# A change to a kernel

A Trainium2 kernel in raw Bass. Each change is traced through the code before it is run; then its result is given, and at the end why.

## The inputs

From the reference program:

~~~python
kernel_name = 'mk_perceiver_d2_seqx_r2_e4c3b0'
~~~

The reference program's inputs, by name, type and shape:

~~~text
x: float32 [1, 512, 512]
ctx_1024: float32 [1, 8192, 512]
mask_BxS2_bk0: bool [1, 8192]
mask_Bx1xSxS2_ik1: int32 [1, 1, 512, 8192]
L0_xattn_Wq: float32 [512, 512]
L0_xattn_bq: float32 [512]
L0_xattn_Wkv: float32 [1024, 512]
L0_xattn_bkv: float32 [1024]
L0_xattn_qn_w: float32 [32]
L0_xattn_qn_b: float32 [32]
L0_xattn_kn_w: float32 [32]
L0_xattn_kn_b: float32 [32]
L0_xattn_Wo: float32 [512, 512]
L0_xattn_bo: float32 [512]
L0_attn_w_qkv: float32 [512, 1536]
L0_attn_b_qkv: float32 [1536]
L0_attn_w_out: float32 [512, 512]
L0_attn_b_out: float32 [512]
L0_ffn_router: float32 [512, 8]
L0_ffn_W1: float32 [8, 512, 2048]
L0_ffn_W2: float32 [8, 2048, 512]
L1_xattn_Wq: float32 [512, 512]
L1_xattn_bq: float32 [512]
L1_xattn_Wk: float32 [512, 512]
L1_xattn_bk: float32 [512]
L1_xattn_Wv: float32 [512, 512]
L1_xattn_bv: float32 [512]
L1_xattn_Wo: float32 [512, 512]
L1_xattn_bo: float32 [512]
L1_attn_cantor_coords: float32 [1024]
L1_attn_Wq: float32 [512, 512]
L1_attn_Wk: float32 [512, 512]
L1_attn_Wv: float32 [512, 512]
L1_attn_Wo: float32 [512, 512]
L1_attn_bo: float32 [512]
L1_ffn_Wg: float32 [512, 8]
L1_ffn_W1: float32 [8, 512, 1024]
L1_ffn_W2: float32 [8, 1024, 512]
~~~

## The kernel

This version passes the check below. Parts that the changes do not touch are left out, as marked.

~~~python
from contextlib import ExitStack
import numpy as np
import concourse.bass as bass
from concourse import mybir
F32 = mybir.dt.float32
BF16 = mybir.dt.bfloat16
I32 = mybir.dt.int32
U8 = mybir.dt.uint8
ALU = mybir.AluOpType
ACT = mybir.ActivationFunctionType
AX = mybir.AxisListType
P = 128
D = 512
T = 512
NQ = T // P
DC = D // P
H = 16
HD = D // H
G = P // HD
S2 = 8192
KB = 512
NB = S2 // KB
KT_ = KB // P
E = 8
NR = 15
# ... lines 26 to 29 left out
NP = 4
BIAS_PARTS = (1, 3)
VEC = ["L0x_bq", "L0x_bk", "L0x_bv", "L0a_bq", "L0a_bk", "L0a_bv", "L1x_bq", "L1x_bk", "L1x_bv", "zero",
       "qn_w", "qn_b", "kn_w", "kn_b"]
C_N0, C_L0, C_N1, C_L1, C_NR, C_E, C_M = 0, 1, 32, 33, 64, 65, 81
# ... lines 35 to 65 left out
def in_parts(a):
    bf = mybir.dt.np(BF16)
    parts = []
    for _ in range(3):
        parts.append(a.astype(bf))
        a = a - parts[-1].astype(np.float32)
    return np.stack(parts, axis=-3)
class Attention:
    def __init__(self, name, wq, wk, wv, wo, bo, fixed=None, count=None, norm=False, row_mask=False,
                 keys_begun=False, lists=None, first=False):
        self.name, self.wq, self.wk, self.wv, self.wo, self.bo = name, wq, wk, wv, wo, bo
        self.fixed = fixed
        self.count = count
        self.norm = norm
        self.row_mask = row_mask
        self.keys_begun = keys_begun
        self.lists = lists
        self.first = first
        self.keys_of, self.queries_of = [(0, KB)] * NQ, [(0, T)] * KT_
        if fixed is not None:
            self.keys_of = [(max(0, P * q - WINDOW) if fixed else P * q, min(KB, P * q + P + WINDOW) if fixed else KB)
                            for q in range(NQ)]
            self.queries_of = [(max(0, P * k - WINDOW) if fixed else 0, min(T, P * k + P + WINDOW) if fixed else P * k + P)
                               for k in range(KT_)]
        self.order = list(range(KT_))[::-1] if fixed == 0 else list(range(KT_))
        self.bq, self.bk, self.bv = [f"{name}_b{x}" if name != "L1a" else "zero" for x in "qkv"]
class Chip:
    pass
# ... lines 94 to 107 left out
def raise_all(nc, m):
    raises, m.raises = m.raises, []
    if not raises:
        return
    for j, (sem, amount) in enumerate(raises):
        (nc.gpsimd, nc.sync, nc.vector)[j % 3].sem_inc(sem, amount)
    nc.all_engine_barrier()
# ... lines 115 to 132 left out
def active_blocks(nc, m, tag, count):
    weights_loaded, vectors_loaded, x_loaded = m.sem(tag + "_wk"), m.sem(tag + "_vectors"), m.sem(tag + "_x")
    steps_done, products_done, loaded = m.sem(tag + "_dve"), m.sem(tag + "_pe"), m.sem(tag + "_loaded")
    F, POS, LST = m.small[0:NB, 80:81], m.small[0:NB, 82:83], m.small[0:NB, 84:84 + NB]
    class Parts:
        listed, listed_at = steps_done, 10
        weights, vectors, x = weights_loaded, vectors_loaded, x_loaded
# ... lines 140 to 149 left out
        def vector(dve):
            v = nc.vector
            v.memset(m.CTL[:, :], 0).then_inc(steps_done, 1)
            v.memset(m.MINUS1[:, :], -1.0).then_inc(steps_done, 1)
            dve.wait_ge(loaded, 32)
            v.tensor_copy(m.IDB[:, :], m.ident[:, :]).then_inc(steps_done, 1)
            v.tensor_reduce(F, m.KM[0:NB, 0:KB], AX.X, ALU.max).then_inc(steps_done, 1)
            v.memset(m.ONEB[:, :], 1.0).then_inc(steps_done, 1)
            v.tensor_copy(m.PICK[:, :], m.pick.to_broadcast([P, P])).then_inc(steps_done, 1)
            dve.wait_ge(steps_done, 6)
            v.tensor_scalar(F, F, 0.0, None, ALU.is_gt).then_inc(steps_done, 1)
            dve.wait_ge(products_done, 1)
            v.tensor_copy(POS, m.bank[2][0:NB, 0:1]).then_inc(steps_done, 1)
            dve.wait_ge(steps_done, 8)
            v.tensor_scalar(LST, m.ramp[0:NB, 1:NB + 1], POS, F, ALU.is_equal, ALU.mult).then_inc(steps_done, 1)
            dve.wait_ge(products_done, 2)
            v.tensor_copy(m.CTL[0:1, count:count + 1 + NB], m.bank[3][0:1, 0:1 + NB]).then_inc(steps_done, 1)
            dve.wait_ge(steps_done, 10)
        @staticmethod
        def tensor(pe):
            t = nc.tensor
            pe.wait_ge(loaded, 32)
            pe.wait_ge(steps_done, 7)
            t.matmul(m.bank[2][0:NB, 0:1], m.upto[0:NB, 0:NB], F, start=True, stop=True).then_inc(products_done, 1)
            pe.wait_ge(steps_done, 9)
            t.matmul(m.bank[3][0:1, 0:1], m.ones[0:NB, 0:1], F, start=True, stop=True)
            t.matmul(m.bank[3][0:1, 1:1 + NB], m.index[0:NB, 0:1], LST, start=True, stop=True).then_inc(products_done, 1)
    return Parts
def unmasked_blocks(nc, m, tag, unmasked, count):
    steps_done, products_done = m.sem(tag + "_dve"), m.sem(tag + "_pe")
    F, POS, LST, RF = m.small[0:NB, 80:81], m.small[0:NB, 82:83], m.small[0:NB, 84:84 + NB], m.small[:, 116:120]
    class Parts:
        listed, listed_at = steps_done, 12
# ... lines 183 to 206 left out
        def tensor(pe):
            t = nc.tensor
            pe.wait_ge(steps_done, 4)
            for q in range(NQ):
                t.matmul(m.bank[0][0:NB, 0:1], unmasked[:, q, :], m.ones[:, 0:1], start=q == 0, stop=q == NQ - 1)
            for q in range(NQ):
                t.matmul(m.bank[0][0:NB, 1 + q:2 + q], m.ones[:, 0:NB], RF[:, q:q + 1], start=False, stop=True,
                         skip_group_check=True)
            for q in range(NQ):
                last = t.matmul(m.bank[1][:, q * P:(q + 1) * P], m.RA[:, q:q + 1].to_broadcast([P, P]), m.ident[:, :],
                                start=True, stop=True)
            last.then_inc(products_done, 1)
            pe.wait_ge(steps_done, 9)
            t.matmul(m.bank[2][0:NB, 0:1], m.upto[0:NB, 0:NB], F, start=True, stop=True).then_inc(products_done, 1)
            pe.wait_ge(steps_done, 11)
            t.matmul(m.bank[3][0:1, 0:1], m.ones[0:NB, 0:1], F, start=True, stop=True)
            t.matmul(m.bank[3][0:1, 1:1 + NB], m.index[0:NB, 0:1], LST, start=True, stop=True).then_inc(products_done, 1)
# ... lines 224 to 230 left out
        def vector(dve):
            v = nc.vector
            for t in range(NQ):
                v.bn_stats(ST[:, 6 * t:6 * t + 6], m.X[:, t, :]).then_inc(steps_done, 1)
            dve.wait_ge(steps_done, 4)
            for t in range(NQ):
                v.bn_aggr(MV[:, 2 * t:2 * t + 2], ST[:, 6 * t:6 * t + 6]).then_inc(steps_done, 1)
            dve.wait_ge(steps_done, 8)
            v.tensor_scalar(SD, MV.rearrange("p (t k) -> p t k", k=2)[:, :, 1], 1e-5, None, ALU.add).then_inc(steps_done, 1)
            dve.wait_ge(std_ready, 1)
            v.reciprocal(SD, SD).then_inc(steps_done, 1)
            dve.wait_ge(steps_done, 10)
            for t in range(NQ):
                v.tensor_scalar(m.XN[:, t, :], m.X[:, t, :], MV[:, 2 * t:2 * t + 1], SD[:, t:t + 1],
                                ALU.subtract, ALU.mult).then_inc(steps_done, 1)
# ... lines 246 to 261 left out
        def tensor(pe):
            pe.wait_ge(steps_done, 14)
            for c in range(DC):
                for t in range(NQ):
                    last = nc.tensor.transpose(m.bank[c][:, t * P:(t + 1) * P], m.XN[:, t, c * P:(c + 1) * P], m.ident[:, :])
                last.then_inc(transposed, 1)
# ... lines 268 to 275 left out
        def vector(dve, q):
            v = nc.vector
            v.bn_stats(ST[:, 6 * q:6 * q + 6], m.X[:, q, :]).then_inc(steps_done, 1)
            dve.wait_ge(steps_done, STEPS * q + 1)
            v.bn_aggr(MV[:, 2 * q:2 * q + 2], ST[:, 6 * q:6 * q + 6]).then_inc(steps_done, 1)
            dve.wait_ge(steps_done, STEPS * q + 2)
            v.tensor_scalar(SD[:, q:q + 1], MV[:, 2 * q + 1:2 * q + 2], 1e-5, None, ALU.add).then_inc(steps_done, 1)
            dve.wait_ge(std_ready, q + 1)
            v.reciprocal(SD[:, q:q + 1], SD[:, q:q + 1]).then_inc(steps_done, 1)
            dve.wait_ge(steps_done, STEPS * q + 4)
            v.tensor_scalar(m.XN[:, q, :], m.X[:, q, :], MV[:, 2 * q:2 * q + 1], SD[:, q:q + 1],
                            ALU.subtract, ALU.mult).then_inc(steps_done, 1)
            if q == NQ - 1:
                dve.wait_ge(steps_done, STEPS * NQ)
# ... lines 290 to 315 left out
def row_maxima(nc, m, L):
# ... lines 317 to 320 left out
    S = active_blocks(nc, m, n + "_active", L.count) if L.first else None
# ... lines 322 to 328 left out
    zeroed, slots_cleared, slots_zeroed = (m.sem(n + x) for x in ("_zeroed", "_slots", "_parts_zero"))
# ... lines 330 to 349 left out
    def after_quad(k, todo, first=0):
# ... lines 351 to 362 left out
    B = to_raise(m, dyn, further)
# ... lines 364 to 374 left out
    class Parts:
# ... lines 376 to 772 left out
        def vector(dve):
# ... lines 774 to 859 left out
            if norm:
# ... lines 861 to 869 left out
                for half in range(2):
                    dve.wait_ge(scores_ready, B + half + 1)
                    s = m.KW[:, 2 * half:2 * half + 2, :]
                    v.tensor_tensor(s, s, m.pair[1 + half], ALU.mult).then_inc(scores_taken, 1)
# ... lines 874 to 877 left out
            else:
                dve.wait_ge(steps_done, 2)
                for c in range(DC):
                    dve.wait_ge(q_projected, c + 1)
                    v.scalar_tensor_tensor(QF[:, c, :], m.bank[c % 2], m.vec(L.bq)[:, c:c + 1],
                                           m.RAROWS[:, :], ALU.add, ALU.mult).then_inc(q_read, 1)
# ... lines 884 to 895 left out
    A = Chip()
# ... lines 897 to 903 stand in the diff
    n = L.name
# ... lines 905 to 907 left out
    parts = m.NMX.rearrange("p (a w) -> p a w", w=HD)
    class Parts:
# ... lines 910 to 914 left out
        def vector(dve):
            v = nc.vector
            dve.wait_ge(A.slots_zeroed, 2)
            v.tensor_scalar(parts[:, :, 0], m.MX[:, :], -1.0, None, ALU.mult).then_inc(steps_done, 1)
            dve.wait_ge(steps_done, 1)
            v.scalar_tensor_tensor(R, m.MX[:, :], -1.0, parts[:, :, 0], ALU.mult, ALU.subtract).then_inc(steps_done, 1)
            dve.wait_ge(steps_done, 2)
            v.tensor_copy(parts[:, :, 1], R).then_inc(steps_done, 1)
            dve.wait_ge(steps_done, 3)
            v.tensor_tensor(parts[:, :, 2], R, parts[:, :, 1], ALU.subtract).then_inc(steps_done, 1)
        @staticmethod
        def vector_flags(dve, nb):
            v = nc.vector
            F = m.small[0:1, 64:64 + NB]
            dve.wait_ge(summed, 1)
            v.tensor_reduce(F, m.bank[0][0:1, 0:NQ * NB].rearrange("p (t b) -> p b t", b=NB), AX.X, ALU.add).then_inc(flags_written, 1)
# ... lines 931 to 940 left out
        def scalar(act):
            for c in (1, 3):
                act.wait_ge(transposed, c + 1)
                nc.scalar.activation(m.SHIFT[:, c, :], m.bank[4 + c], ACT.Copy).then_inc(odd_written, 1)
        @staticmethod
        def tensor(pe, values_read, masks_summed):
            t = nc.tensor
            if L.row_mask:
                pe.wait_ge(steps_done, 1)
                pe.wait_ge(A.mask_summed, masks_summed)
                t.matmul(m.bank[0][0:1, 0:NQ * NB], m.ones[:, 0:1], m.SUMS[:, :, :], start=True, stop=True).then_inc(summed, 1)
            pe.wait_ge(steps_done, 4)
            pe.wait_ge(A.v_read, values_read)
            for c in range(DC):
                for q in range(NQ):
                    at = (q * DC + c) * P
                    last = t.matmul(m.bank[4 + c][:, q * P:(q + 1) * P], m.NMX[:, at:at + P], m.IDB[:, :], start=True, stop=True)
                last.then_inc(transposed, 1)
    return Parts
def project_out(nc, m, L, router_loaded):
    n = L.name + "_out"
    denominators, inverted, spread = (m.sem(n + x) for x in ("_den", "_inv", "_spread"))
    normalised, chunk_ready, output_ready, x_added = (m.sem(n + x) for x in ("_norm", "_biased", "_proj", "_x"))
    m.wo_loaded, logits_done = m.sem(n + "_wo"), m.sem(n + "_logits")
# ... lines 965 to 971 stand in the diff
            sp.dma_start(m.RAROWS[:, :], m.d["bo"][L.bo]).then_inc(m.wo_loaded, 16)
        @staticmethod
        def tensor(pe, sum_taken, sums, added_up, additions):
# ... lines 975 to 981 stand in the diff
            last.then_inc(denominators, 1)
            for half in HALVES:
                pe.wait_ge(inverted, 1 + (half is HALVES[1]))
# ... lines 985 to 991 left out
            def logits(q):
# ... lines 993 to 995 left out
                for d in range(DC):
                    last = t.matmul(m.bank[OUT[0]][:, E * q:E * q + E], m.XNT[:, d, q * P:(q + 1) * P], m.WR[:, d, :],
                                    start=d == 0, stop=d == DC - 1)
                last.then_inc(logits_done, 1)
            pe.wait_ge(m.wo_loaded, 32)
# ... lines 1001 to 1013 stand in the diff
                    logits(q - 2)
# ... lines 1015 to 1019 left out
        @staticmethod
        def gpsimd(pool):
            pool.wait_ge(m.wo_loaded, 32)
            for q in range(NQ):
                nc.gpsimd.tensor_tensor(m.X[:, q, :], m.X[:, q, :], m.RAROWS[:, :], ALU.add).then_inc(x_added, 1)
        @staticmethod
# ... lines 1026 to 1032 stand in the diff
                N.root(act, q)
                if q:
                    N.copy(act, q - 1)
            N.copy(act, NQ - 1)
            act.wait_ge(N.ready, NQ)
        @staticmethod
        def vector(dve):
            v = nc.vector
            dve.wait_ge(denominators, 1)
            for half in HALVES:
                v.reciprocal(INV[:, half], m.bank[0][:, half]).then_inc(inverted, 1)
            for c in range(DC):
                dve.wait_ge(spread, DC + c + 1)
                v.tensor_tensor(m.OACC[:, c, :], m.OACC[:, c, :], m.bank[SPREAD[c]], ALU.mult).then_inc(normalised, 1)
            dve.wait_ge(x_added, NQ)
            for q in range(NQ):
                dve.wait_ge(output_ready, q + 1)
                v.tensor_tensor(m.X[:, q, :], m.X[:, q, :], m.bank[OUT[q]], ALU.add).then_inc(x_added, 1)
                dve.wait_ge(x_added, NQ + q + 1)
                N.vector(dve, q)
            if router_loaded is not None:
                dve.wait_ge(logits_done, NQ)
    return Parts
def weighted_values(nc, m, L, weights, A):
    M = shifts(nc, m, L, A)
    slots_cleared, next_loaded = m.sem(L.name + "_slots"), m.sem(L.name + "_next")
    m.fresh = []
    n = L.name + "_pv"
    mask_loaded, scores_ready, exp_ready, product_done, sum_taken = (m.sem(n + x) for x in ("_mask", "_scores", "_exp", "_product", "_psum"))
    added_up, bias_ready, sum_zeroed = (m.sem(n + x) for x in ("_acc", "_bias", "_zeroed"))
    keys_loaded = [m.sem(f"{n}_keys{c}") for c in range(DC)]
    steps = [(c, k) for c in range(DC) for k in range(KT_)]
# ... lines 1065 to 1069 left out
    B = to_raise(m, dyn, {product_done: NP - 1, sum_taken: NP - 1, added_up: 1})
    BP, BA = (B + NP - 1, B + 1) if dyn else (0, 0)
    O = project_out(nc, m, L, next_loaded if L.fixed is not None else None)
    def tile_free(i, s):
        return i * NS + s - NP + 1 + BP if dyn else max(0, s - NP + 1)
    class Parts:
        @staticmethod
        def sync(sp, nb):
# ... lines 1078 to 1083 left out
            def load_keys(block, c):
                sp.dma_start(m.KF[:, c, :], m.KSAVE[one(block), :, c, :].rearrange("a p n -> (a p) n")).then_inc(keys_loaded[c], 16)
                sp.dma_start(m.V[:, :, c * P:(c + 1) * P],
                             m.VSAVE[one(block), :, :, c * P:(c + 1) * P].rearrange("a p k n -> (a p) k n")).then_inc(keys_loaded[c], 16)
            if dyn:
                if L.row_mask:
                    wait_alone(sp, A.bias_ready, nb + A.B)
# ... lines 1091 to 1096 stand in the diff
            for to, src in weights:
                sp.dma_start(to[:, :, :], m.d[src].rearrange("(c p) n -> p c n", p=P)).then_inc(next_loaded, 16)
            if L.fixed == 0:
                sp.dma_start(m.YS[:, :], m.d["zeros"].to_broadcast(list(m.YS.shape))).then_inc(slots_cleared, 16)
                sp.wait_ge(slots_cleared, 16)
            if not dyn:
                sp.wait_ge(next_loaded, 16 * len(weights))
                return
            def body(i):
                with sp.If(i + 1 < nb):
                    wait_alone(sp, bias_ready, i * KT_ + KT_ + B)
                    load_mask(i + 1)
                    for c in range(DC):
                        wait_alone(sp, product_done, i * NS + (c + 1) * KT_ + BP)
                        load_keys(i, c)
            active_loop(sp, nb, body)
            sp.wait_ge(next_loaded, 16 * len(weights))
        @staticmethod
        def tensor(pe, nb):
# ... lines 1116 to 1130 left out
            def scores(i, s, masked):
# ... lines 1132 to 1145 left out
                elif not dyn:
                    parts = BIAS_PARTS[L.fixed] if kt[k] in (0, KT_ - 1) else 1
# ... lines 1148 to 1197 left out
        def gpsimd(pool, nb):
            O.gpsimd(pool)
# ... lines 1200 to 1220 left out
        def vector(dve, nb):
# ... lines 1222 to 1231 left out
            def body(i):
# ... lines 1233 to 1239 left out
                for s, (c, k) in enumerate(steps):
# ... lines 1241 to 1245 left out
                    dve.wait_ge(sum_taken, i * NS + s + BP)
                    dst = m.PSUMS[c][:, :, q0:q1]
                    if k == 0 and (q0, q1) == (0, T) and not dyn:
                        v.tensor_copy(dst, m.PE_[:, s % NP]).then_inc(sum_taken, 1)
                    else:
                        v.tensor_tensor(dst, dst, m.PE_[:, s % NP, :, q0:q1], ALU.add).then_inc(sum_taken, 1)
# ... lines 1252 to 1263 left out
            if dyn:
                for kb in range(1, KT_):
                    bias(0, kb)
# ... lines 1267 to 1296 stand in the diff
    scattered, gathered = m.sem(tag + "_scattered"), [m.sem(f"{tag}_gathered{j}") for j in range(2 * NQ)]
    next_loaded, next_keys, next_copied = (m.sem(f"{tag}_next{x}") for x in ("_loaded", "_keys", "_copied"))
    N = normalised_tiles(nc, m, tag + "_next", (2, 3, 4, 5)) if following else None
    shares_turned, shares_copied, last_ready, out_stored = (m.sem(tag + x) for x in ("_share_tr", "_share_in", "_last", "_out"))
    m.fresh = []
    w1_loaded, w2_loaded, hidden_ready, w2_used = ([m.sem(f"{tag}_{x}_{k}") for k in range(NF)] for x in ("w1", "w2", "h", "used"))
    rows_loaded, transposed, tokens_copied = (m.sem(tag + x) for x in ("_rows", "_tr", "_tokens"))
    activated, hidden_copied, extra_ready, extra_copied = (m.sem(tag + x) for x in ("_sigmoid", "_act", "_extra", "_extra_in"))
    extra_summed, output_copied, extra_output_copied = (m.sem(tag + x) for x in ("_folded", "_yout", "_yextra"))
    output_stored, extra_stored = m.sem(tag + "_ystored"), m.sem(tag + "_xstored")
# ... lines 1307 to 1313 stand in the diff
    ONE = [s[:, 32:64], s[:, 64:96]]
    T1, T2 = s[:, 96:128], s[:, 128:160]
# ... lines 1316 to 1329 left out
    earlier = m.earlier.rearrange("p (a b) -> p a b", b=E - 1).unsqueeze(1).to_broadcast([P, NQ, E, E - 1])
# ... lines 1331 to 1336 left out
    XE = m.KF[:, :, :].rearrange("p c n -> p (c n)")[:, 0:DC * RS].rearrange("p (c n) -> p c n", n=RS)
    EX = m.V[:, :, :].rearrange("p c n -> p (c n)")[:, 0:8 * RS].rearrange("p (a b n) -> p a b n", a=2, b=2)
    HS = m.PB[:, :, :, :].rearrange("p a b n -> p (a b n)")[:, 0:4 * NF * RS].rearrange("p (a n) -> p a n", n=RS)
    Y, YX4, YX = m.PS[:, 0, :], m.PS[:, 1, :], m.PS[0:XTRA, 2, :]
    GY = m.ACC[:, :, :, :].rearrange("p a c n -> p (a c) n")
    HOT = m.ACC[:, :, :, :].rearrange("p a c n -> p (a c n)")[:, 0:2 * NQ * RS].rearrange("p (e q n) -> p e q n", e=2, q=NQ)
    SHARE, SHARE1, SHARES = m.PS[:, 2, :], m.PS[:, 3, 0:P], m.PS[:, 1, :]
    KSRC, NEXT = m.MASK[:, 0], (0, 1, 6, 7)
    hidden = [m.pair[j][:, :, 0:2 * RS] for j in range(2)]
    tokens = m.pair[2][:, :, 0:2 * RS]
# ... lines 1347 to 1355 stand in the diff
                m.steps += 1
                ins.then_inc(steps_done, 1)
                dve.wait_ge(steps_done, m.steps)
            do(v.tensor_copy(LG, m.bank[5][:, 0:32]))
            if probs:
# ... lines 1361 to 1389 left out
            dve.wait_ge(products_done, 1)
# ... lines 1391 to 1393 left out
            dve.wait_ge(products_done, 2)
# ... lines 1395 to 1401 left out
            dve.wait_ge(products_done, 3)
            do(v.tensor_scalar(m.CTL[0:1, C_NR:C_NR + 1], m.bank[3][0:1, 16:17], float(E), None, ALU.add))
            m.mark["counted"] = m.steps
            do(v.tensor_copy(LB, m.bank[3][:, 16:17]))
# ... lines 1406 to 1411 stand in the diff
            do(v.scalar_tensor_tensor(r3(RK), ramp8, float(RS), r3(RK), ALU.mult, ALU.add))
            do(v.tensor_scalar(T1[:, 0:E], m.bank[3][:, E:2 * E], float(RS), float(RS * (E - 1)), ALU.mult, ALU.add))
            do(v.scalar_tensor_tensor(T1[:, 0:E], m.ramp[:, 0:E], -float(RS), T1[:, 0:E], ALU.mult, ALU.add))
            do(v.tensor_tensor(r3(T2), r3(T2), T1[:, 0:E].unsqueeze(1).to_broadcast([P, NQ, E]), ALU.mult))
            do(v.tensor_tensor(RK, RK, T2, ALU.add))
            for k in range(2):
                do(v.tensor_tensor(T2, RK, ONE[k], ALU.mult))
# ... lines 1419 to 1430 stand in the diff
                do(v.reciprocal(BB, AA))
                do(v.tensor_tensor(GW[:, :, 0], MM[0], BB, ALU.mult))
                do(v.tensor_tensor(GW[:, :, 1], MM[1], BB, ALU.mult))
# ... lines 1434 to 1451 left out
            def add_gathered(q):
                for k in range(2):
                    j = 2 * q + k
                    dve.wait_ge(gathered[j], 16)
                    if j:
                        dve.wait_ge(x_added, j)
                    v.scalar_tensor_tensor(m.X[:, q, :], GY[:, j, :], m.GW[:, j:j + 1], m.X[:, q, :],
                                           ALU.mult, ALU.add).then_inc(x_added, 1)
            nr = dve.value_load(m.CTL[0:1, C_NR:C_NR + 1], min_val=0, max_val=NR)
            with dve.Fori(0, NR) as i:
                with dve.If(i < nr):
                    for k in range(NF):
                        out = HS[:, 4 * k:4 * k + 4, :].rearrange("p (a b) n -> p a (b n)", a=2)
                        ex = EX[:, k % 2]
                        if relu2:
# ... lines 1467 to 1469 left out
                            v.tensor_tensor(out, ex, ex, ALU.mult).then_inc(hidden_copied, 1)
                        else:
                            dve.wait_ge(activated, i * NF + k + 1 + B)
                            v.tensor_tensor(out, ex, hidden[k % 2], ALU.mult).then_inc(hidden_copied, 1)
                    with dve.If(i + 1 < nr):
                        wait_alone(dve, transposed, i + 2 + B)
                        v.tensor_copy(XE[:, :, :].rearrange("p (a c) n -> p a (c n)", a=2), tokens).then_inc(tokens_copied, 1)
# ... lines 1477 to 1485 left out
            for q in range(NQ):
                add_gathered(q)
                if following:
# ... lines 1489 to 1506 stand in the diff
                load_w2(slice(0, 1), k)
            if following:
# ... lines 1509 to 1514 stand in the diff
            with sp.Fori(0, NR) as i:
                with sp.If(i < nr):
                    with sp.If(i + 1 < nr):
                        e = bass.ds(sp.value_load(m.CTL[0:1, bass.ds(i + (C_E + 1), 1)], min_val=0, max_val=E - 1), 1)
# ... lines 1519 to 1524 left out
            if result is not None:
                for q in range(NQ):
# ... lines 1527 to 1535 stand in the diff
                    nc.gpsimd.indirect_dma_start(m.XS[:, :], bass.IndirectOffsetOnAxis(ap=m.GSI[:, j:j + 1], axis=0),
                                                 m.XN[:, q, :], None).then_inc(scattered, 16)
            pool.wait_ge(steps_done, m.mark["listed"])
            nr = pool.value_load(m.CTL[0:1, C_NR:C_NR + 1], min_val=E, max_val=NR)
            if XTRA:
                wait_alone(pool, extra_stored, nr * 16 + B)
            wait_alone(pool, output_stored, nr * 16 + B)
            for q in range(NQ):
                for k in range(2):
                    j = 2 * q + k
# ... lines 1546 to 1558 stand in the diff
                with act.If(i < nr):
                    if not relu2:
                        for k in range(NF):
                            act.wait_ge(hidden_ready[k], i + 1 + B)
                            act.wait_ge(hidden_copied, i * NF + max(0, k - 1) + B)
                            nc.scalar.activation(EX[:, k % 2], hidden[k % 2], ACT.Sigmoid).then_inc(activated, 1)
                    with act.If(i + 1 < nr):
                        at = nc.s_assert_within(i, 0, NR - 2, skip_runtime_bounds_check_because="inside If(i + 1 < nr)")
                        act.wait_ge(scattered, 2 * NQ * 16)
                        wait_alone(act, transposed, i + 2 + B)
# ... lines 1569 to 1574 stand in the diff
                    wait_alone(act, output_copied, i + 1 + B)
                    def store():
                        act.dma_start(YS[bass.ds(i, 1), 0:P, :].rearrange("a s d -> (a s) d"), Y).then_inc(output_stored, 16)
                    if result is None:
# ... lines 1579 to 1582 left out
                    if XTRA:
                        wait_alone(act, extra_output_copied, i + 1 + B)
                        act.dma_start(YS[bass.ds(i, 1), P:RS, :].rearrange("a s d -> (a s) d"), YX).then_inc(extra_stored, 16)
            if following:
                act.wait_ge(tokens_copied, nr + B)
                for c in range(DC):
                    act.wait_ge(next_keys, c + 1)
                    nc.scalar.activation(m.KF[:, c, :], m.bank[NEXT[c]], ACT.Identity,
                                         bias=m.vec(following.bk)[:, c:c + 1]).then_inc(next_copied, 1)
                    N.root(act, c)
                for q in range(NQ):
# ... lines 1594 to 1601 stand in the diff
            for b in range(NQ - 1):
                last = t.matmul(m.bank[7][:, E * (b + 1):NQ * E].rearrange("p (t e) -> p t e", e=E), m.ones[:, :],
                                r3(SM)[:, b:b + 1, :].to_broadcast([P, NQ - 1 - b, E]), start=False, stop=b == NQ - 2,
                                skip_group_check=True)
            last.then_inc(products_done, 1)
            for q in range(NQ):
                last = t.matmul(m.bank[6][0:E, 0:1], r3(SM)[:, q, :], m.ones[:, 0:1], start=q == 0, stop=q == NQ - 1)
            last.then_inc(products_done, 1)
            def hot_rows(e, q):
                pe.wait_ge(steps_done, m.mark["hot", e, q])
# ... lines 1612 to 1618 left out
            pe.wait_ge(steps_done, m.mark["rounds"])
            t.matmul(m.bank[3][0:E, 0:1], m.upto[0:E, 0:E], RD, start=True, stop=True)
            t.matmul(m.bank[3][:, E:2 * E], RD.to_broadcast([E, P]), m.before[0:E, 0:E], start=True, stop=True)
            t.matmul(m.bank[3][:, 16:17], RD.to_broadcast([E, P]), m.ones[0:E, 0:1], start=True, stop=True).then_inc(products_done, 1)
            hot_rows(0, 2)
            hot_rows(0, 3).then_inc(transposed, 1)
            pe.wait_ge(steps_done, m.mark["of_round"])
            t.matmul(m.bank[6][0:1, 0:16], m.ones[0:E, 0:1], LE, start=True, stop=True).then_inc(products_done, 1)
# ... lines 1627 to 1634 left out
            pe.wait_ge(steps_done, m.mark["counted"])
            nr = pe.value_load(m.CTL[0:1, C_NR:C_NR + 1], min_val=0, max_val=NR)
            with pe.Fori(0, NR) as i:
                with pe.If(i < nr):
                    pe.wait_ge(tokens_copied, i + 1 + B)
# ... lines 1640 to 1647 left out
                    with pe.If(i < 1):
                        for q in range(NQ):
                            last = hot_rows(1, q)
                        last.then_inc(transposed, 1)
# ... lines 1652 to 1657 stand in the diff
                    for k in range(NF):
                        pe.wait_ge(w2_loaded[k], i * 16 + 16 + B)
                        pe.wait_ge(hidden_copied, i * NF + k + 1 + B)
                        if XTRA:
                            for f in range(4):
                                last = t.matmul(YXB[rows(f), :], HS[:, 4 * k + f, P:RS], W2[k][:, f, :],
                                                start=k == 0, stop=k == NF - 1, skip_group_check=True)
                            if k == NF - 1:
                                last.then_inc(extra_ready, 1)
                        for f in range(4):
# ... lines 1668 to 1673 stand in the diff
            if following:
                pe.wait_ge(next_loaded, 64)
                for c in range(DC):
                    if c >= 2:
                        pe.wait_ge(output_copied, nr + B)
                        pe.wait_ge(extra_output_copied, nr + B)
                    for k in range(DC):
                        last = t.matmul(m.bank[NEXT[c]], m.WK[:, k, c * P:(c + 1) * P], KSRC[:, k, :], start=k == 0, stop=k == DC - 1)
# ... lines 1682 to 1695 stand in the diff
        m.d = d
        m.mark = {}
        def sb(name, shape, dt=F32):
            return ctx.enter_context(nc.sbuf_tensor(name, shape, dt))
# ... lines 1700 to 1704 left out
        def layer_done():
            nc.clear_and_free_semaphores(m.open_sems)
            nc.all_engine_barrier()
            m.open_sems = []
        m.sem = sem
        m.X, m.XN, m.XNT = sb("X", [P, NQ, D]), sb("XN", [P, NQ, D]), sb("XNT", [P, DC, T])
# ... lines 1711 to 1727 left out
        m.WQ, m.WK, m.WV = (sb(x, [P, DC, D]) for x in ("WQ", "WK", "WV"))
# ... lines 1729 to 1736 left out
        m.CON, m.VT = sb("CON", [P, len(CONST), P]), sb("VT", [P, len(VEC), 4])
        m.IDB, m.ONEB, m.PICK = (sb(x, [P, P], BF16) for x in ("IDB", "ONEB", "PICK"))
        m.KMW, m.KBIAS = sb("KM", [P, KB // 4], I32), sb("KBIAS", [P, KT_])
        m.KM = m.KMW[:, :].bitcast(U8)
        m.MX, m.MXW = sb("MX", [P, H * NQ]), sb("MXW", [P, H * NQ])
# ... lines 1742 to 1748 stand in the diff
        m.ident, m.gmean, m.before, m.upto, m.ones, m.ramp, m.rows, m.chunk_cols, m.head_cols, m.head_rows, m.chunk_rows = (
            tiles[k] for k in CONST)
        at = CONST.index("ramp")
        m.wide_ramp = m.CON[:, at:at + 2, :].rearrange("p k n -> p (k n)")[:, 0:P + HD]
        m.fold, m.index, m.pick = m.rows[:, HD:2 * HD], m.rows[:, 2 * HD:2 * HD + 1], m.rows[:, 2 * HD + 1:2 * HD + 2]
        m.earlier = m.rows[:, 2 * HD + 4:2 * HD + 4 + E * (E - 1)]
        m.mask_factor, m.mask_offset = m.rows[:, 2 * HD + 2:2 * HD + 3], m.rows[:, 2 * HD + 3:2 * HD + 4]
        m.vec = lambda name: m.VT[:, VEC.index(name), :]
        banks = ctx.enter_context(nc.psum_tensor("banks", [P, 8, 512], F32))
        m.bank = [banks[:, i, :] for i in range(8)]
        m.pair = [banks[:, 2 * i:2 * i + 2, :] for i in range(3)]
        m.KSAVE = nc.dram_tensor("k_saved", (NB + 1, P, DC, KB), F32, kind="Internal").ap()
        m.VSAVE = nc.dram_tensor("v_saved", (NB + 1, P, KT_, D), F32, kind="Internal").ap()
        m.XS, m.YS = (nc.dram_tensor(x, ((NR + 1) * (P + HD), D), F32, kind="Internal").ap() for x in ("x_slots", "y_slots"))
        UNWAITED[:] = [nc.alloc_semaphore(name="unwaited")]
# ... lines 1764 to 1779 stand in the diff
    d = {"x": a["x"][0]}
# ... lines 1781 to 1783 left out
    d["mask_k"] = mask.T.reshape(NB, KT_, P, T).transpose(0, 2, 1, 3)
# ... lines 1785 to 1822 left out
~~~

## The check

Each version is built for the chip and then run in the instruction-level simulator with its race detector on. The run must end, and the outputs must be finite and agree with the reference within bounds. A version can fail by a data race, a semaphore race, a deadlock, NaN or inf, wrong values, a read of memory that it has not written, or a refusal by the build. The simulator fills memory that was never written with NaN and refuses most reads of bytes that still belong to an earlier tile.

## Change 1, to the kernel above

~~~diff
--- before.py
+++ after.py
@@ -897,7 +897,7 @@
     A.parts = Parts
     A.slots_zeroed, A.zeroed, A.context_loaded = slots_zeroed, zeroed, context_loaded
     A.v_projected, A.v_read, A.mask_summed, A.bias_ready = v_projected, v_read, mask_summed, bias_ready
-    A.B = B
+    A.B, A.slots_cleared = B, slots_cleared
     A.first_loads = S.first_loads if S else None
     return A
 def shifts(nc, m, L, A):
@@ -965,7 +965,10 @@
     INV, SPREAD, OUT = m.DACC[:, 0, :], (1, 2, 3, 4), (5, 6, 7, 0)
     WO, HALVES = m.WV, (slice(0, T // 2), slice(T // 2, T))
     N = normalised_tiles(nc, m, n, SPREAD)
+    biased = L.bv != "zero"
+    chunk_final = chunk_ready if biased else normalised
     class Parts:
+        denominators_summed, projected = denominators, output_ready
         @staticmethod
         def load_output_weights(sp):
             sp.dma_start(WO[:, :, :], m.d[L.wo].rearrange("(c p) n -> p c n", p=P)).then_inc(m.wo_loaded, 16)
@@ -975,7 +978,7 @@
             t = nc.tensor
             for c in range(DC):
                 if c in (0, DC - 1):
-                    pe.wait_ge(sum_taken, sums - (c == 0))
+                    pe.wait_ge(sum_taken, sums - (KT_ if c == 0 else 0))
                 for g in range(G):
                     last = t.matmul(m.bank[0][rows(g), :], m.chunk_cols[:, rows(c)], m.PSUMS[c][:, g, :],
                                     start=c == 0, stop=c == DC - 1, skip_group_check=True)
@@ -1001,13 +1004,13 @@
             if router_loaded is not None:
                 pe.wait_ge(router_loaded, 16)
             pe.wait_ge(added_up, additions)
-            pe.wait_ge(chunk_ready, 1)
+            pe.wait_ge(chunk_final, 1)
             for q in range(NQ):
                 project(q, 0)
             for q in range(NQ):
                 for c in range(1, DC):
                     if q == 0:
-                        pe.wait_ge(chunk_ready, c + 1)
+                        pe.wait_ge(chunk_final, c + 1)
                     last = project(q, c)
                 last.then_inc(output_ready, 1)
                 if q > 1:
@@ -1026,7 +1029,7 @@
         def scalar(act):
             a = nc.scalar
             a.activation(m.WARM[:, 0:1], m.ones[0:1, 0:1], ACT.Sqrt)
-            for c in range(DC):
+            for c in range(DC if biased else 0):
                 act.wait_ge(normalised, c + 1)
                 a.activation(m.OACC[:, c, :], m.OACC[:, c, :], ACT.Identity, bias=m.vec(L.bv)[:, c:c + 1]).then_inc(chunk_ready, 1)
             for q in range(NQ):
@@ -1091,6 +1094,8 @@
                     load_mask(nb)
                 wait_alone(sp, A.context_loaded, nb * 16 + 16 + A.B)
                 wait_alone(sp, A.v_projected, nb * KT_ + A.B)
+                if L.row_mask:
+                    sp.wait_ge(product_done, KT_ + BP)
             else:
                 sp.wait_ge(A.v_projected, KT_)
             O.load_output_weights(sp)
@@ -1267,30 +1272,44 @@
                 dve.wait_ge(A.zeroed, DC + 1)
             over_blocks(dve, L, nb, body)
             O.vector(dve)
-    return Parts
-def attention(nc, m, L, weights):
+    W = Chip()
+    W.parts, W.slots_cleared, W.cleared = Parts, slots_cleared, L.fixed == 0
+    W.denominators, W.output_ready = O.denominators_summed, O.projected
+    return W
+def attention(nc, m, L, weights, then=None):
     A = row_maxima(nc, m, L)
-    first, second = A.parts, weighted_values(nc, m, L, weights, A)
+    W = weighted_values(nc, m, L, weights, A)
+    first, second, third = A.parts, W.parts, then(A, W) if then else None
     if A.first_loads:
         A.first_loads(nc.sync)
     raise_all(nc, m)
     with nc.Block() as block:
+        @block.vector
+        def _(dve):
+            second.vector(dve, first.vector(dve))
+            if third:
+                third.vector(dve)
         @block.sync
         def _(sp):
             second.sync(sp, first.sync(sp))
+            if third:
+                third.sync(sp)
         @block.tensor
         def _(pe):
             second.tensor(pe, first.tensor(pe))
+            if third:
+                third.tensor(pe)
         @block.scalar
         def _(act):
             second.scalar(act, first.scalar(act))
+            if third:
+                third.scalar(act)
         @block.gpsimd
         def _(pool):
             second.gpsimd(pool, first.gpsimd(pool))
-        @block.vector
-        def _(dve):
-            second.vector(dve, first.vector(dve))
-def mixture(nc, m, tag, w1, w2, F, RS, probs, relu2, following=None, result=None):
+            if third:
+                third.gpsimd(pool)
+def mixture(nc, m, tag, w1, w2, F, RS, probs, relu2, A, W, following=None, result=None):
     NF = F // KB
     XTRA = RS - P
     steps_done, products_done, exp_ready = (m.sem(tag + x) for x in ("_rt_dve", "_rt_pe", "_rt_act"))
@@ -1307,7 +1326,6 @@
     unstored = 16 if result is not None else 0
     B = to_raise(m, True, {output_stored: unstored})
     BO = B + unstored
-    raise_all(nc, m)
     x_added = m.sem(tag + "_xadd")
     s = m.small
     LG = s[:, 0:32]
@@ -1347,9 +1365,9 @@
     YB, YXB = m.bank[6], m.bank[7]
     slots = (NR + 1) * RS
     XS, YS = (t[0:slots, :].rearrange("(r s) d -> r s d", s=RS) for t in (m.XS, m.YS))
-    with nc.Block() as block:
-        @block.vector
-        def _(dve):
+    class Parts:
+        @staticmethod
+        def vector(dve):
             v = nc.vector
             m.steps = 0
             def do(ins):
@@ -1406,6 +1424,12 @@
             do(v.tensor_scalar(CU, m.bank[3][0:E, 0:1], float(E), None, ALU.add))
             do(v.tensor_scalar(LE, m.ramp[0:E, 0:16], CU, None, ALU.is_ge))
             m.mark["of_round"] = m.steps
+            dve.wait_ge(transposed, 1 + B)
+            v.tensor_copy(XE[:, :, :].rearrange("p (a c) n -> p a (c n)", a=2), tokens).then_inc(tokens_copied, 1)
+            do(v.tensor_copy(m.CTL[0:1, C_E:C_E + E], m.ramp[0:1, 0:E]))
+            dve.wait_ge(products_done, 4)
+            do(v.tensor_copy(m.CTL[0:1, C_E + E:C_E + 16], m.bank[6][0:1, E:16]))
+            m.mark["listed"] = m.steps
             for q in range(NQ):
                 one_hot(1, q)
             do(v.tensor_scalar(T2, RK, float(RS), None, ALU.is_ge))
@@ -1419,12 +1443,6 @@
                 do(v.tensor_reduce(GS[:, :, k], r3(T2), AX.X, ALU.add))
             do(v.tensor_copy(m.GSI[:, :], m.GS[:, :]))
             m.mark["slots"] = m.steps
-            dve.wait_ge(transposed, 1 + B)
-            v.tensor_copy(XE[:, :, :].rearrange("p (a c) n -> p a (c n)", a=2), tokens).then_inc(tokens_copied, 1)
-            do(v.tensor_copy(m.CTL[0:1, C_E:C_E + E], m.ramp[0:1, 0:E]))
-            dve.wait_ge(products_done, 4)
-            do(v.tensor_copy(m.CTL[0:1, C_E + E:C_E + 16], m.bank[6][0:1, E:16]))
-            m.mark["listed"] = m.steps
             if probs:
                 do(v.tensor_tensor(AA, MM[0], MM[1], ALU.add))
                 do(v.tensor_scalar(AA, AA, 1e-8, None, ALU.add))
@@ -1489,18 +1507,17 @@
                     dve.wait_ge(x_added, 2 * q + 2)
                     N.vector(dve, q)
             if result is not None:
-                dve.wait_ge(shares_turned, 1)
-                v.tensor_copy(SHARES, m.bank[0]).then_inc(shares_copied, 1)
                 for q in range(NQ):
                     dve.wait_ge(last_ready, q + 1)
                     dve.wait_ge(x_added, 2 * NQ + q)
-                    v.tensor_tensor(m.X[:, q, :], m.X[:, q, :], m.bank[2 + q], ALU.add).then_inc(x_added, 1)
-        @block.sync
-        def _(sp):
+                    v.tensor_tensor(m.X[:, q, :], m.X[:, q, :], m.bank[1 + q], ALU.add).then_inc(x_added, 1)
+        @staticmethod
+        def sync(sp):
             def load_w1(e, k):
                 sp.dma_start(W1[k], m.d[w1][e, k].rearrange("a p c n -> (a p) c n")).then_inc(w1_loaded[k], 16)
             def load_w2(e, k):
                 sp.dma_start(W2[k], m.d[w2][e, k].rearrange("a p c n -> (a p) c n")).then_inc(w2_loaded[k], 16)
+            sp.wait_ge(W.denominators, 1)
             for k in range(NF):
                 load_w1(slice(0, 1), k)
             for k in range(NF):
@@ -1509,6 +1526,8 @@
                 b = bass.ds(sp.value_load(m.CTL[0:1, following.count + 1:following.count + 2], min_val=0, max_val=NB - 1), 1)
                 sp.dma_start(KSRC[:, :, :], m.d["ctx"][b].rearrange("a p c k -> (a p) c k")).then_inc(next_loaded, 16)
                 for t, src in ((m.WK, following.wk), (m.WQ, following.wq), (m.WV, following.wv)):
+                    if t is m.WV:
+                        sp.wait_ge(W.output_ready, NQ)
                     sp.dma_start(t[:, :, :], m.d[src].rearrange("(c p) n -> p c n", p=P)).then_inc(next_loaded, 16)
             sp.wait_ge(steps_done, m.mark["listed"])
             nr = sp.value_load(m.CTL[0:1, C_NR:C_NR + 1], min_val=0, max_val=NR)
@@ -1527,9 +1546,11 @@
                     wait_alone(sp, x_added, 2 * NQ + q + 1)
                     sp.dma_start(result[q * P:(q + 1) * P, :], m.X[:, q, :]).then_inc(out_stored, 16)
                 sp.wait_ge(out_stored, NQ * 16)
-        @block.gpsimd
-        def _(pool):
+        @staticmethod
+        def gpsimd(pool):
             pool.wait_ge(steps_done, m.mark["slots"])
+            if W.cleared:
+                pool.wait_ge(A.slots_cleared, 16)
             for q in range(NQ):
                 for k in range(2):
                     j = 2 * q + k
@@ -1546,13 +1567,17 @@
                     nc.gpsimd.indirect_dma_start(GY[:, j, :], None, m.YS[:, :],
                                                  bass.IndirectOffsetOnAxis(ap=m.GSI[:, j:j + 1], axis=0)).then_inc(gathered[j], 16)
             pool.wait_ge(gathered[2 * NQ - 1], 16)
-        @block.scalar
-        def _(act):
+        @staticmethod
+        def scalar(act):
+            if W.cleared:
+                act.wait_ge(W.slots_cleared, 16)
+            nc.scalar.activation(m.WARM[:, 2:3], m.MINUS1[0:1, :], ACT.Exp)
             act.wait_ge(steps_done, m.mark["exp"])
             if probs:
                 nc.scalar.activation(LG, LG, ACT.Exp).then_inc(exp_ready, 1)
             else:
                 nc.scalar.activation(AA, AA, ACT.Exp).then_inc(exp_ready, 1)
+                nc.scalar.activation(m.WARM[:, 3:4], m.MINUS1[0:1, :], ACT.Sigmoid)
             act.wait_ge(steps_done, m.mark["counted"])
             nr = act.value_load(m.CTL[0:1, C_NR:C_NR + 1], min_val=0, max_val=NR)
             with act.Fori(0, NR) as i:
@@ -1569,6 +1594,10 @@
                         act.dma_start(ROWS, XS[bass.ds(at + 2, 1), 0:P, :].rearrange("a s d -> (a s) d")).then_inc(rows_loaded, 16)
                         if XTRA:
                             act.dma_start(ROWSX, XS[bass.ds(at + 2, 1), P:RS, :].rearrange("a s d -> (a s) d")).then_inc(rows_loaded, 16)
+                    if result is not None:
+                        with act.If(i + 1 >= nr):
+                            act.wait_ge(shares_turned, 1)
+                            nc.scalar.activation(SHARES, m.bank[5], ACT.Copy).then_inc(shares_copied, 1)
                     act.wait_ge(output_stored, i * 16 + BO)
                     act.wait_ge(w2_used[NF - 1], i + 1 + B)
                     nc.scalar.activation(Y, YB, ACT.Copy).then_inc(output_copied, 1)
@@ -1594,8 +1623,8 @@
                     N.copy(act, q)
                 act.wait_ge(next_copied, DC)
                 act.wait_ge(N.ready, NQ)
-        @block.tensor
-        def _(pe):
+        @staticmethod
+        def tensor(pe):
             t = nc.tensor
             pe.wait_ge(steps_done, m.mark["selected"])
             t.matmul(m.bank[7][:, 0:NQ * E], m.before[:, :], SM, start=True, stop=False, skip_group_check=True)
@@ -1652,6 +1681,11 @@
                     with pe.If(i >= 1):
                         with pe.If(i + 1 < nr):
                             transposes(i + 1)
+                        if result is not None:
+                            with pe.If(i + 1 >= nr):
+                                for q in range(NQ):
+                                    last = t.transpose(m.bank[5][:, q * P:(q + 1) * P], SHARE[:, q * P:(q + 1) * P], m.ident[:, :])
+                                last.then_inc(shares_turned, 1)
                     pe.wait_ge(output_copied, i + B)
                     if XTRA:
                         pe.wait_ge(extra_output_copied, i + B)
@@ -1668,6 +1702,12 @@
                             last = t.matmul(YB, HS[:, 4 * k + f, 0:P], W2[k][:, f, :],
                                             start=k + f == 0, stop=(k == NF - 1 and f == 3), skip_group_check=True)
                         last.then_inc(w2_used[k], 1)
+                    if result is not None:
+                        with pe.If(i + 1 >= nr):
+                            pe.wait_ge(shares_copied, 1)
+                            pe.wait_ge(output_copied, i + 1 + B)
+                            for q in range(NQ):
+                                t.matmul(m.bank[1 + q], SHARES[:, q * P:(q + 1) * P], Y, start=True, stop=True).then_inc(last_ready, 1)
                     if XTRA:
                         pe.wait_ge(extra_copied, i + 1 + B)
                         t.matmul(YXB[0:XTRA, :], m.fold[:, 0:XTRA], YX4, start=True, stop=True).then_inc(extra_summed, 1)
@@ -1682,14 +1722,7 @@
                     last.then_inc(next_keys, 1)
                 for q in range(NQ):
                     N.turn(pe, q)
-            if result is not None:
-                for q in range(NQ):
-                    last = t.transpose(m.bank[0][:, q * P:(q + 1) * P], SHARE[:, q * P:(q + 1) * P], m.ident[:, :])
-                last.then_inc(shares_turned, 1)
-                pe.wait_ge(shares_copied, 1)
-                pe.wait_ge(output_copied, nr + B)
-                for q in range(NQ):
-                    t.matmul(m.bank[2 + q], SHARES[:, q * P:(q + 1) * P], Y, start=True, stop=True).then_inc(last_ready, 1)
+    return Parts
 def build(nc, d, out):
     with ExitStack() as ctx:
         m = Chip()
@@ -1742,7 +1775,7 @@
         m.RA, m.RN, m.WR = sb("RA", [P, NQ]), sb("RN", [P, NQ]), sb("WR", [P, DC, E])
         m.GS, m.GW, m.GSI = sb("GS", [P, 2 * NQ]), sb("GW", [P, 2 * NQ]), sb("GSI", [P, 2 * NQ], I32)
         m.UNMASKED = m.SUMS = sb("UNMASKED", [P, NQ, NB])
-        m.WARM = sb("WARM", [1, 2])
+        m.WARM = sb("WARM", [1, 4])
         m.EPS, m.MINUS1 = sb("EPS", [P, 1]), sb("MINUS1", [P, 1])
         m.small, m.CTL = sb("small", [P, 264]), sb("CTL", [1, C_M + NB + 1], I32)
         tiles = {k: m.CON[:, i, :] for i, k in enumerate(CONST)}
@@ -1764,16 +1797,18 @@
         attention(nc, m, Attention("L0x", "L0x_wq", "L0x_wk", "L0x_wv", "L0x_wo", 0, count=C_N0, norm=True, first=True),
                   ((m.WK, "L0a_wk"), (m.WQ, "L0a_wq")))
         layer_done()
-        attention(nc, m, Attention("L0a", "L0a_wq", "L0a_wk", "L0a_wv", "L0a_wo", 1, fixed=0, lists=C_N1), ((m.WR, "L0f_router"),))
-        layer_done()
         L1x = Attention("L1x", "L1x_wq", "L1x_wk", "L1x_wv", "L1x_wo", 2, count=C_N1, row_mask=True, keys_begun=True)
-        mixture(nc, m, "L0f", "L0f_w1", "L0f_w2", 2048, P + HD, False, False, L1x)
+        def first_mixture(A, W):
+            return mixture(nc, m, "L0f", "L0f_w1", "L0f_w2", 2048, P + HD, False, False, A, W, following=L1x)
+        attention(nc, m, Attention("L0a", "L0a_wq", "L0a_wk", "L0a_wv", "L0a_wo", 1, fixed=0, lists=C_N1),
+                  ((m.WR, "L0f_router"),), first_mixture)
         layer_done()
         attention(nc, m, L1x, ((m.WK, "L1a_wk"), (m.WQ, "L1a_wq")))
         layer_done()
-        attention(nc, m, Attention("L1a", "L1a_wq", "L1a_wk", "L1a_wv", "L1a_wo", 3, fixed=1), ((m.WR, "L1f_router"),))
-        layer_done()
-        mixture(nc, m, "L1f", "L1f_w1", "L1f_w2", 1024, P, True, True, result=out)
+        def second_mixture(A, W):
+            return mixture(nc, m, "L1f", "L1f_w1", "L1f_w2", 1024, P, True, True, A, W, result=out)
+        attention(nc, m, Attention("L1a", "L1a_wq", "L1a_wk", "L1a_wv", "L1a_wo", 3, fixed=1), ((m.WR, "L1f_router"),),
+                  second_mixture)
         layer_done()
 def laid_out(i):
     a = {k: np.asarray(v) for k, v in i.items()}
~~~

### Trace

1. The hunks in order.
   - `A.slots_cleared` is exported.
   - `project_out`: `chunk_final` is `normalised` where `bv` is "zero", and `denominators` and `output_ready` are exported.
   - The denominators wait becomes `sums - KT_`.
   - Projection waits on `chunk_final`, and the ACT bias loop is empty for an unbiased layer.
   - `weighted_values` sync: a wait on `product_done` for `row_mask`.
   - `attention`: vector is traced first, and a third part is appended on five engines.
   - `mixture`: `raise_all` and its Block are dropped.
   - DVE: the first XE copy and the CTL list move ahead of `one_hot(1, q)`.
   - The share product moves into the last round: bank 5, then banks 1 to 4.
   - sync, gpsimd and scalar get waits on W and A semaphores; WARM grows to 4 columns.
   - `build` passes the mixtures as callbacks.

2. Denominators. Steps run (c, k) with KT_ = 4, so one block has 16. For c = 0 the PE waits for `sums - 4`, which covers steps 0 to 11, so `PSUMS[0..2]` are final. At c = 3 it waits for `sums`. Is bank 0 overwritten while a score bank is unread? The PE's own queue put every product ahead of this point, and a product needs its exponential. The Trainium skill states that matmuls complete in program order. The bank that holds products is in left-out lines; its drain by `added_up` was already waited for only later. No conflict is visible.

3. Unbiased path, L1a. DVE multiplies `OACC[:, c]` and increments `normalised`; PE waits for c + 1. The only skipped work is an in-place ACT add of a zero vector. For L0x, L0a and L1x `chunk_ready` still follows `normalised`. The values match.

4. `sp.wait_ge(product_done, KT_ + BP)` for L1x: can it lock? Pool starts with `pool.wait_ge(m.wo_loaded, 32)`, and `wo_loaded` now sits behind four products. With NP = 4, tiles 0 to 3 need no reuse: `tile_free` for s = 3 is `BP`, which the raise supplies. DVE sums may stall on a Pool zeroing, but sums gate only a fifth tile. The mask load precedes the wait. Nothing printed makes the first four products need what Pool does after its `wo_loaded` wait. `body(0)` waits for the same number, so it is reached.

5. Trace order and raises. `m.mark` is filled by `third.vector`, and the other engines read it. The vector function is now traced first, so "selected", "slots" and "listed" exist when sync, PE, ACT and Pool use them. `then(A, W)` runs before `raise_all(nc, m)`, so the mixture's raises are applied ahead of the block. Two `to_raise` calls already accumulated before one `raise_all`. `shares_turned`, `shares_copied` and `last_ready` are used from zero.

6. Without the block barrier, what protects reused buffers?
   - sync: `W1` and `W2` load after `denominators`, which follows all products and sums. `KSRC` is MASK and follows too. WV holds WO, and its load waits for `output_ready` NQ. WK and WQ serve projections that are earlier.
   - CTL at `C_N1` was written by DVE before its sums; `denominators` follows those.
   - LG from bank 5: `O.vector` ends with `logits_done` NQ.
   - PE's write of bank 7 waits for "selected", which is after DVE read OUT bank 7. Banks 1 to 4 were copied to XNT before the logits could run.
   - XS scatter waits for `A.slots_cleared`; YS stores wait for `W.slots_cleared`. Both increments happen only for `fixed == 0`, and `W.cleared` is exactly that.
   The locations of W1 and W2 are left out.

7. Moved DVE code. DVE marks "of_round", then waits for `transposed` 1 + B, which PE gives from `hot_rows(0, 3)` before its own wait on "of_round". `products_done` 4 follows the `LE` matmul, which needs only "of_round". No edge returns to `one_hot(1, q)`. PE's `hot_rows(1, q)` waits for its own mark within round 0, and DVE reaches that before its loop. No cycle.

8. Share product. `nr` is at least E = 8, so the last trip has i ≥ 7 and passes `If(i >= 1)`. On trip 0 neither branch runs, on trip 3 `transposes(4)` runs, and on trip nr − 1 the transposes go to bank 5. Does bank 5 still hold unread tokens? PE waited for `tokens_copied` i + 1 + B this trip and issues no transposes for trip i + 1. Bank 5 is free. The removed PE code read SHARE without another wait; earlier `hidden_copied` waits order it.

9. ACT in the last trip waits for `shares_turned` 1, copies bank 5 to SHARES, then waits for `w2_used` and copies Y. PE turns the shares before its W2 matmuls, then waits for `shares_copied` and `output_copied` i + 1. Each wait has its producer ahead of it. SHARES is `PS[:, 1]`, Y is `PS[:, 0]`; XTRA = 0, so YX4 is unused.

10. Banks 1 to 4 of the final product. `hidden[0]` and `hidden[1]` hold banks 0 to 3; the W2 loop waited for every `hidden_copied` of this trip, so they are read. Bank 4 held tokens that were copied. DVE reads `bank[1 + q]` after `last_ready` q + 1, while PE moves to the next bank. There are four increments for NQ = 4. No bank is shared.

11. WARM columns 2 and 3 are one-element ACT writes from MINUS1, set in the first layer by `memset`. The size [1, 4] covers them. Growth is 8 bytes per partition.

12. Weighing. No printed line gives a fault. The riskiest new access is the mixture's W1 load beside the attention tail, closed by `sp.wait_ge(W.denominators, 1)` as far as the buffers are printed. Left over are hidden aliases, which would show as a data race, and the delayed `wo_loaded`, for which Pool waits. The forecast is that the version passes.

Verdict before the run: it passes the check (chance of passing: 74 in 100).

### Result

The version failed with a data race.

~~~text
PsumBankConflict: PSUM bank conflict (core 0): PE WRITE(banks) and the earlier DVE READ(banks) both use PSUM bank 3, partitions 0-31, and nothing orders them: the earlier instruction is DVE instruction #589 and engine PE is only synchronized with DVE instructions through #580.
Prior Instruction I-4180 : DVE TensorScalarPtr wait:S[L0f_rt_dve]>=35 out=[dt.float32@small_set+96:[[264, 128], [1, 8]]] in=[dt.float32@banks_set+1544:[[4096, 128], [1, 8]], 160, 1120] op0=AluOpType.mult reverse0=False op1=AluOpType.add reverse1=False apply_transpose=False is_tensor_scalar_addr=False is_scalar_tensor_tensor=False is_tensor_tensor_scan=False negate_second_output=False  update:S[L0f_rt_dve]++1
Current Instruction I-5181 :  PE Matmult out=[dt.float32@banks_set+1536:[[4096, 128], [1, 160]]] in=[dt.float32@KF_set:[[2048, 128], [1, 160]], dt.float32@BIG_set+2304:[[16384, 128], [1, 128]]] start_tensor_calc=True stop_tensor_calc=False tile_size=(128, 128) tile_position=(0, 0) 
~~~

## Trying a fix

The prior DVE read covers bank 3 columns 8 to 15 (1544 - 1536) and writes small+96: `T1[:, 0:E]` from `m.bank[3][:, E:2 * E]`. The PE matmul reads XE in KF and writes bank 3, part of `hidden[1]`. Moving the first XE copy raises `tokens_copied` before this read. Counting back from #589, through T1, RK, T2, four one-instruction `one_hot` calls (likely) and two CTL copies, the XE copy is #580, exactly where PE's knowledge ends. PE's `counted` wait is older still. Before the change, the copy followed "slots", so it covered the read. PE must wait for the T1 step. Moving that step earlier would rest on `one_hot`'s left-out body; a mark and a PE wait keep both moved pieces. The bank 6 list read is already ordered by the later `hidden_copied`.

~~~diff
--- before.py
+++ after.py
@@ -1436,4 +1436,5 @@
             do(v.scalar_tensor_tensor(r3(RK), ramp8, float(RS), r3(RK), ALU.mult, ALU.add))
             do(v.tensor_scalar(T1[:, 0:E], m.bank[3][:, E:2 * E], float(RS), float(RS * (E - 1)), ALU.mult, ALU.add))
+            m.mark["bases"] = m.steps
             do(v.scalar_tensor_tensor(T1[:, 0:E], m.ramp[:, 0:E], -float(RS), T1[:, 0:E], ALU.mult, ALU.add))
             do(v.tensor_tensor(r3(T2), r3(T2), T1[:, 0:E].unsqueeze(1).to_broadcast([P, NQ, E]), ALU.mult))
@@ -1662,5 +1663,5 @@
                         last = t.transpose(out[:, P:RS], ROWSX[:, d * P:(d + 1) * P], m.ident[0:XTRA, 0:XTRA])
                 last.then_inc(transposed, 1)
-            pe.wait_ge(steps_done, m.mark["counted"])
+            pe.wait_ge(steps_done, m.mark["bases"])
             nr = pe.value_load(m.CTL[0:1, C_NR:C_NR + 1], min_val=0, max_val=NR)
             with pe.Fori(0, NR) as i:
~~~

PE enters the loop only after DVE has finished the bank 3 read; the later mark also covers "counted" and hence CTL. DVE needs only `transposed` 1 + B and `products_done` 4 to get there, both issued earlier by PE, so no cycle appears. No buffer or increment is added. A second fault may remain in the last-round share product or hidden buffer aliases, but the printed waits there hold, so passing is likelier than not. Chance of passing: 80 in 100.

The patched version passed the check.

The run confirms the PE wait on `m.mark["bases"]` under this check; it was not run on a chip. It cures the fault and keeps both moved pieces, but holds back every first-round product, also those into banks 0 to 2, until the T1 step has read bank 3. The count to #580 leans on `one_hot`'s left-out body, as the try's "likely" admits.

## Why change 1 failed

The deciding rule, from the message, is that something must order two engines' accesses to one PSUM bank and partitions. In the earlier kernel the T1 read stood before the XE copy, and `do` waits for each step, so `pe.wait_ge(tokens_copied, i + 1 + B)` also ordered PE behind the read.

On a chip, not run, the Trainium skill's PSUM page gives `PSUM_COLLISION` and wrong read data when such accesses overlap; a product landing first would also replace the counts.

The trace in hindsight. Step 7 went wrong. It took up the moved DVE block and asked only about deadlock: "No edge returns to `one_hot(1, q)`... No cycle." That finding holds, and the patched version relies on it, but it does not show that giving `tokens_copied` earlier is harmless. The increment was also the release that let PE overwrite banks 0 to 3, and the printed T1 line after the copy still read one of them.

Step 10 named the banks of `hidden[0]` and `hidden[1]` but applied them only to the final share product. Step 12's "No printed line gives a fault" was therefore false, and it placed the remaining risk in aliases and the delayed `wo_loaded`. Step 4's last reason is also loose: `body(0)` makes that wait only inside `sp.If(i + 1 < nb)`, though the patched version ran to its end, so the count was reached; the PE lines that raise it are left out. Step 5 holds: the vector part is traced first, so the new mark exists when PE's wait is built.

To carry over. When a semaphore increment is moved earlier on an engine, list every access that it now precedes, and check whether the work it releases uses the same PSUM bank and partitions, or conflicts on the same SBUF bytes, with nothing else to order the two.
